# Tail of the MoE feed-forward: the gated-SiLU step of the first half of the last batch placed on GpSimd instead of VectorE

A Trainium2 kernel in raw Bass, reviewed for correctness before it was run.

## The reference

~~~python
import numpy as np
import jax
import jax.numpy as jnp
def _softmax(x, axis=-1):
    return jax.nn.softmax(x, axis=axis)
def _gelu(x):
    return jax.nn.gelu(x, approximate=True)
def _silu(x):
    return jax.nn.silu(x)
def _sigmoid(x):
    return jax.nn.sigmoid(x)
def _layernorm(x, axis=-1, eps=1e-05):
    m = jnp.mean(x, axis=axis, keepdims=True)
    v = jnp.var(x, axis=axis, keepdims=True)
    return (x - m) / jnp.sqrt(v + eps)
def _scatter_add(tgt, idx, src, axis=0):
    return tgt.at[idx].add(src)
def _segment_sum(src, seg, n):
    return jax.ops.segment_sum(src, seg, n)
kernel_name = 'mk_seq_postln_d1_jaxref_r4_98ecc4'
def setup_inputs(seed: int=0):
    np.random.seed(seed)
    _w = jnp.asarray
    def _L0_attn_setup():
        import jax, jax.numpy as jnp
        import numpy as np
        B, T, H = (4, 512, 512)
        def _wkv(time_decay, time_first, k, v):
            td = -jnp.exp(time_decay.astype(jnp.float32))
            tf = time_first.astype(jnp.float32)
            kT = jnp.swapaxes(k, 0, 1).astype(jnp.float32)
            vT = jnp.swapaxes(v, 0, 1).astype(jnp.float32)
            bd = (k.shape[0], k.shape[2])
            init = (jnp.zeros(bd, jnp.float32), jnp.zeros(bd, jnp.float32), jnp.full(bd, -1e+38, jnp.float32))
            def step(carry, kv_t):
                num, den, mx = carry
                kt, vt = kv_t
                mfo = jnp.maximum(mx, kt + tf)
                e1 = jnp.exp(mx - mfo)
                e2 = jnp.exp(kt + tf - mfo)
                out = (e1 * num + e2 * vt) / (e1 * den + e2)
                mfs = jnp.maximum(mx + td, kt)
                e1s = jnp.exp(mx + td - mfs)
                e2s = jnp.exp(kt - mfs)
                return ((e1s * num + e2s * vt, e1s * den + e2s, mfs), out)
            _, outT = jax.lax.scan(step, init, (kT, vT))
            return jnp.swapaxes(outT, 0, 1).astype(k.dtype)
        key = jax.random.key(seed)
        ks = jax.random.split(key, 10)
        s = 0.02
        return {'hidden': jax.random.normal(ks[0], (B, T, H), jnp.float32), 'time_decay': jax.random.normal(ks[1], (H,), jnp.float32), 'time_first': jax.random.normal(ks[2], (H,), jnp.float32), 'time_mix_key': jax.random.uniform(ks[3], (1, 1, H), jnp.float32), 'time_mix_value': jax.random.uniform(ks[4], (1, 1, H), jnp.float32), 'time_mix_receptance': jax.random.uniform(ks[5], (1, 1, H), jnp.float32), 'Wk': jax.random.normal(ks[6], (H, H), jnp.float32) * s, 'Wv': jax.random.normal(ks[7], (H, H), jnp.float32) * s, 'Wr': jax.random.normal(ks[8], (H, H), jnp.float32) * s, 'Wo': jax.random.normal(ks[9], (H, H), jnp.float32) * s}
    _L0_attn_in = _L0_attn_setup()
    def _L0_ffn_setup():
        import jax, jax.numpy as jnp
        import numpy as np
        H = 512
        E = 8
        K = 2
        I = 16
        key = jax.random.key(seed)
        k1, k2, k3, k4 = jax.random.split(key, 4)
        B, T = (2, 1024)
        x = jax.random.normal(k1, (B, T, H), dtype=jnp.float32)
        router_w = jax.random.normal(k2, (E, H), dtype=jnp.float32) / np.sqrt(H)
        down_w = jax.random.normal(k3, (E, I, H), dtype=jnp.float32) / np.sqrt(H)
        up_w = jax.random.normal(k4, (E, H, I), dtype=jnp.float32) / np.sqrt(I)
        return {'x': x, 'router_w': router_w, 'down_w': down_w, 'up_w': up_w}
    _L0_ffn_in = _L0_ffn_setup()
    _d = {'L0_attn_hidden': _L0_attn_in['hidden'], 'L0_attn_time_decay': _L0_attn_in['time_decay'], 'L0_attn_time_first': _L0_attn_in['time_first'], 'L0_attn_time_mix_key': _L0_attn_in['time_mix_key'], 'L0_attn_time_mix_value': _L0_attn_in['time_mix_value'], 'L0_attn_time_mix_receptance': _L0_attn_in['time_mix_receptance'], 'L0_attn_Wk': _L0_attn_in['Wk'], 'L0_attn_Wv': _L0_attn_in['Wv'], 'L0_attn_Wr': _L0_attn_in['Wr'], 'L0_attn_Wo': _L0_attn_in['Wo'], 'L0_ffn_router_w': _L0_ffn_in['router_w'], 'L0_ffn_down_w': _L0_ffn_in['down_w'], 'L0_ffn_up_w': _L0_ffn_in['up_w']}
    _x0 = _d['L0_attn_hidden']
    _d['L0_attn_hidden'] = jax.random.normal(jax.random.fold_in(jax.random.key(seed), 1), (8, 512, 512), dtype=_x0.dtype)
    del _x0
    return _d
def reference(L0_attn_hidden, L0_attn_time_decay, L0_attn_time_first, L0_attn_time_mix_key, L0_attn_time_mix_value, L0_attn_time_mix_receptance, L0_attn_Wk, L0_attn_Wv, L0_attn_Wr, L0_attn_Wo, L0_ffn_router_w, L0_ffn_down_w, L0_ffn_up_w):
    def _L0_attn_ref(hidden, time_decay, time_first, time_mix_key, time_mix_value, time_mix_receptance, Wk, Wv, Wr, Wo):
        import jax, jax.numpy as jnp
        import numpy as np
        B, T, H = (4, 512, 512)
        def _wkv(time_decay, time_first, k, v):
            td = -jnp.exp(time_decay.astype(jnp.float32))
            tf = time_first.astype(jnp.float32)
            kT = jnp.swapaxes(k, 0, 1).astype(jnp.float32)
            vT = jnp.swapaxes(v, 0, 1).astype(jnp.float32)
            bd = (k.shape[0], k.shape[2])
            init = (jnp.zeros(bd, jnp.float32), jnp.zeros(bd, jnp.float32), jnp.full(bd, -1e+38, jnp.float32))
            def step(carry, kv_t):
                num, den, mx = carry
                kt, vt = kv_t
                mfo = jnp.maximum(mx, kt + tf)
                e1 = jnp.exp(mx - mfo)
                e2 = jnp.exp(kt + tf - mfo)
                out = (e1 * num + e2 * vt) / (e1 * den + e2)
                mfs = jnp.maximum(mx + td, kt)
                e1s = jnp.exp(mx + td - mfs)
                e2s = jnp.exp(kt - mfs)
                return ((e1s * num + e2s * vt, e1s * den + e2s, mfs), out)
            _, outT = jax.lax.scan(step, init, (kT, vT))
            return jnp.swapaxes(outT, 0, 1).astype(k.dtype)
        shifted = jnp.pad(hidden, ((0, 0), (1, 0), (0, 0)))[:, :-1]
        key = hidden * time_mix_key + shifted * (1.0 - time_mix_key)
        value = hidden * time_mix_value + shifted * (1.0 - time_mix_value)
        rec = hidden * time_mix_receptance + shifted * (1.0 - time_mix_receptance)
        k = key @ Wk
        v = value @ Wv
        r = jax.nn.sigmoid(rec @ Wr)
        rwkv = _wkv(time_decay, time_first, k, v)
        return r * rwkv @ Wo
    def _L0_ffn_ref(x, router_w, down_w, up_w):
        import jax, jax.numpy as jnp
        import numpy as np
        H = 512
        E = 8
        K = 2
        I = 16
        logits = jnp.einsum('bth,eh->bte', x, router_w)
        weights = jax.nn.softmax(logits, axis=-1)
        top_w, top_idx = jax.lax.top_k(weights, K)
        topk_mask = jnp.sum(jax.nn.one_hot(top_idx, E, dtype=x.dtype), axis=-2)
        gate = weights * topk_mask
        h = jnp.einsum('bth,eih->beti', x, down_w)
        a = jax.nn.silu(h)
        expert_out = jnp.einsum('beti,ehi->beth', a, up_w)
        out = jnp.einsum('beth,bte->bth', expert_out, gate)
        return out
    x = L0_attn_hidden
    x = _layernorm(x + _L0_attn_ref(x, L0_attn_time_decay, L0_attn_time_first, L0_attn_time_mix_key, L0_attn_time_mix_value, L0_attn_time_mix_receptance, L0_attn_Wk, L0_attn_Wv, L0_attn_Wr, L0_attn_Wo), axis=-1)
    x = _layernorm(x + _L0_ffn_ref(x, L0_ffn_router_w, L0_ffn_down_w, L0_ffn_up_w), axis=-1)
    return x
_drawn_inputs = setup_inputs
def setup_inputs(seed=0):
    import zlib
    import numpy as np
    out = dict(_drawn_inputs(seed))
    spreads = {}
    factors = {'L0_attn_time_mix_key': 4.851,
     'L0_attn_time_mix_receptance': 5.471,
     'L0_attn_Wk': 3.529,
     'L0_attn_Wr': 3.493,
     'L0_attn_time_first': 3.13}
    for name, (base, spread) in spreads.items():
        noise = np.random.default_rng([zlib.crc32(name.encode()), seed]).standard_normal(out[name].shape)
        drawn = base * np.exp(spread * noise) if base else spread * noise
        out[name] = jnp.asarray(drawn.astype(out[name].dtype))
    for name, factor in factors.items():
        out[name] = (out[name] * factor).astype(out[name].dtype)
    return out
~~~

## The kernel before

This version passed the check below.

Parts that the change does not touch are left out, as marked.

~~~python
import math
from contextlib import ExitStack
import concourse.bass as bass
from concourse import mybir
F32 = mybir.dt.float32
F32R = mybir.dt.float32r
ALU = mybir.AluOpType
ACT = mybir.ActivationFunctionType
AX = mybir.AxisListType
NB, T, H = 8, 512, 512
C = H // 128
NT = T // 128
E, I = 8, 16
EI = E * I
HD = EI + E
U = NB * C
LAST = NB - 1
NEG = -1e38
EPS = 1e-5
NKT = 4
NRW = 7
CLIP = 22.0
E_CLIP = math.exp(-CLIP)
TABLES = "natural_log_exp_and_others"
def rwkv_moe_postln(nc, x, xt, vec, wk, wv, wr, wo, dr, up, tri, out):
    with ExitStack() as ctx:
        def sb(name, shape, dt=F32):
            return ctx.enter_context(nc.sbuf_tensor(name, shape, dt))
        def bank(name):
            return ctx.enter_context(nc.psum_tensor(name, [128, 512], F32))
        def sem(name):
            return ctx.enter_context(nc.semaphore(name))
        WKH, WKL = sb("WKH", [128, C, H], F32R), sb("WKL", [128, C, H], F32R)
        WVH, WVL = sb("WVH", [128, C, H], F32R), sb("WVL", [128, C, H], F32R)
        WRH, WRL = sb("WRH", [128, C, H], F32R), sb("WRL", [128, C, H], F32R)
        WOH, WOL = sb("WOH", [128, C, H], F32R), sb("WOL", [128, C, H], F32R)
        DR = sb("DR", [128, C, HD])
        UP = sb("UP", [128, H])
        IDN = sb("IDN", [128, 128])
        TRI = sb("TRI", [128, E * E])
        VEC = sb("VEC", [128, 5, C])
        CST = sb("CST", [128, 4, C])
        XT = sb("XT", [128, C, T + 1])
        XN = [sb(f"XN{i}", [128, NT, H]) for i in range(2)]
        D = sb("D", [128, C, T])
        KT = sb("KT", [128, NKT, T])
        KH, KL = sb("KH", [128, C, T], F32R), sb("KL", [128, C, T], F32R)
        VH, VL = sb("VH", [128, C, T], F32R), sb("VL", [128, C, T], F32R)
        RH, RL = sb("RH", [128, C, T], F32R), sb("RL", [128, C, T], F32R)
        M = sb("M", [128, T + 1])
        EX = sb("EX", [128, 2, T])
        NUM, DEN = sb("NUM", [128, T + 1]), sb("DEN", [128, T + 1])
        NU, DQ = sb("NU", [128, T]), sb("DQ", [128, T])
        JUNK = sb("JUNK", [128, T])
        RW = sb("RW", [128, NRW, T])
        TH, TL = sb("TH", [128, C, 128], F32R), sb("TL", [128, C, 128], F32R)
        X1T = sb("X1T", [128, C, T])
        HS = [sb(f"HS{i}", [128, NT, HD]) for i in range(2)]
        AGT = sb("AGT", [128, T])
        GS = sb("GS", [128, 3, NT * E])
        GM = sb("GM", [128, 3, NT])
        SUM1, SQ1, LV1, RS1, NM1 = (sb(n + "1", [128, 3 * NT]) for n in ("SUM", "SQ", "LV", "RS", "NM"))
        ST, MV = sb("ST", [128, 7, 6]), sb("MV", [128, 7, 2])
        SQ2, LV2, RS2 = (sb(n + "2", [128, 3 * NT]) for n in ("SQ", "LV", "RS"))
        SUMU, NMU, ZERO = sb("SUMU", [128, 1]), sb("NMU", [128, 1]), sb("ZERO", [128, 1])
        PK = [bank("PK0"), bank("PK1")]
        PV, PR = bank("PV"), bank("PR")
        PP, PH, PT, PU = bank("PP"), bank("PH"), bank("PT"), bank("PU")
        TD, NTD, CC, QB = (CST[:, i, :] for i in range(4))
# ... lines 70 to 84 left out
        STEPS = [(b, 0, NT) for b in range(LAST)] + [(LAST, 0, NT // 2), (LAST, NT // 2, NT)]
# ... lines 86 to 89 left out
        class Part:
            def __init__(self, k):
                self.b, lo, hi = STEPS[k]
                self.tiles, self.n = range(NT * self.b + lo, NT * self.b + hi), hi - lo
                tail = self.b == LAST
                hs = spare[:, 0:NT * HD].rearrange("p (n h) -> p n h", n=NT) if tail else HS[self.b % 2]
                gs = spare[:, 640:736].rearrange("p (i e) -> p i e", i=3) if tail else GS
                gm = spare[:, 768:780].rearrange("p (i n) -> p i n", i=3) if tail else GM
                s1, s2, pairs = (M, DEN, NUM) if tail else (X1T[:, 0, :], X1T[:, 1, :], X1T[:, 1, :])
                self.s1, self.s2 = (a[:, EI * lo:EI * hi] for a in (s1, s2))
                self.gt, self.eq = (pairs[:, o + E * E * lo:o + E * E * hi] for o in (0, 256))
                self.hs = hs[:, lo:hi, :]
                self.gs = [gs[:, i, E * lo:E * hi] for i in range(3)]
                self.gm = [gm[:, i, lo:hi] for i in range(3)]
                self.agt = (DQ if tail else NU if k == LAST - 1 else AGT)[:, 128 * lo:128 * hi]
                self.turned_at = ((PK[0], PH)[lo // 2] if tail else PP if k == LAST - 1 else PU)[:, 0:128 * (hi - lo)]
            def tiled(self, a):
                return a.rearrange("p (n h) -> p n h", n=self.n)
        PARTS = [Part(k) for k in range(len(STEPS))]
# ... lines 109 to 131 left out
        MEASURED = [NT * LAST + 1, NT * LAST + 2, NT * LAST + 3]
        MEASURED1 = [NT * LAST + 1, NT * LAST + 3]
        ADDED = NT * LAST + 2
        FINISHED = [ADDED, NT * LAST + 3]
# ... lines 136 to 139 left out
        def hs_at(t):
            p = PARTS[step_of(t)]
            return p.hs[:, t - p.tiles[0], :]
        FIRST, SPLIT = NT, NT * LAST
        def rw_at(u):
# ... lines 145 to 152 left out
        q = sems("vec ws00 ws01 ws02 ws10 ws11 ws12 ws20 ws21 ws22 wo dr up tri out0 out1 out2 out3 xt0 xt1 xt2 xt3 xn0 xn1 xn2 xn3 xm0 xm1 xm2 xm3 "
                 "rh rl7 woh wol wol1 th tl cm idn etd td cc hw lwk lwv lwr z0 d0 "
                 "d kt hi lo k v r kc vc rc m w rl eb ea eq den p num bb c e rr t g ln f rw "
                 "wo_ res st1 mv1 sq1 lv1 rs1 nm1 nrp tr x1t h hc gx gm gd gr gs gw gt ge gq ga gk gg "
                 "sa se sl sg sh agd agt agc up_ res2 st2 mv2 sq2 lv2 rs2 nrm2 fin upx upm upc")
        block = ctx.enter_context(nc.Block())
        SLOTS = range(U)
# ... lines 160 to 242 left out
        def _(eng):
# ... lines 244 to 370 left out
            def ffn_turn(k):
                p = PARTS[k]
                eng.wait_ge(q["agd"], k + 1)
                if k > LAST:
                    eng.wait_ge(q["res"], NT * NB)
# ... lines 376 to 383 left out
                for n in range(p.n):
                    o = slice(128 * n, 128 * n + 128)
                    last = eng.transpose(p.turned_at[:, o], p.s2[:, o], IDN[:, :])
                last.then_inc(q["agt"], 1)
            def ffn_add(t):
# ... lines 389 to 391 left out
            def ffn_up(t):
                b, n = divmod(t, NT)
                k = step_of(t)
                o = 128 * (t - PARTS[k].tiles[0])
                if t == 0:
                    eng.wait_ge(q["upc"], 1)
# ... lines 398 to 410 left out
                elif b < LAST:
                    eng.wait_ge(q["res2"], t)
                eng.matmul(up_at(t), PARTS[k].agt[:, o:o + 128], UP[:, :],
                           start=(t != ADDED), stop=True).then_inc(q["up_"], 1)
            eng.wait_ge(q["z0"], 1)
# ... lines 416 to 494 left out
        def _(eng):
# ... lines 496 to 590 left out
            def ffn_in(k):
                p = PARTS[k]
                eng.wait_ge(q["hc"], p.tiles[-1] + 1)
                eng.wait_ge(q["agd"], min(k, LAST))
                act("sa", p.tiled(p.s1), p.hs[:, :, 0:EI], ACT.Relu, bias=CLIP)
                eng.wait_ge(q["gd"], k + 1)
                act("gx", p.gs[0], p.gs[0], ACT.Exp)
                eng.wait_ge(q["sa"], k + 1)
                act("se", p.s1, p.s1, ACT.Exp, scale=-1.0)
                eng.wait_ge(q["se"], k + 1)
                act("sl", p.s1, p.s1, ACT.Ln, bias=1.0, scale=math.exp(CLIP))
                eng.wait_ge(q["sl"], k + 1)
                act("sg", p.s1, p.s1, ACT.Exp, scale=-1.0)
            def ffn_out(k):
                p = PARTS[k]
                eng.wait_ge(q["agt"], k + 1)
                if k < LAST - 1:
# ... lines 608 to 730 left out
        def _(eng):
            def scan_max(u):
                j = u % C
                eng.wait_ge(q["k"], u + 1)
                eng.wait_ge(q["w"], u)
                eng.tensor_tensor_scan(M[:, 1:T + 1], TD[:, j:j + 1].to_broadcast([128, T]), PK[u % 2][:, :], NEG,
                                       ALU.add, ALU.max).then_inc(q["m"], 1)
            def lead(u):
# ... lines 739 to 742 left out
            def scan_den(u):
                eng.wait_ge(q["eb"], u + 1)
                eng.wait_ge(q["ea"], u + 1)
                eng.wait_ge(q["e"], u)
                eng.tensor_tensor_scan(DEN[:, 1:T + 1], PK[u % 2][:, :], EX[:, 0, :], 0.0, ALU.mult, ALU.add)\
                   .then_inc(q["den"], 1)
            def value_kept(u):
                b = EX[:, 0, :]
                eng.wait_ge(q["v"], u + 1)
                eng.wait_ge(q["den"], u + 1)
                eng.tensor_tensor(b, b, PV[:, :], ALU.mult).then_inc(q["p"], 1)
            def value_now(u):
                eng.wait_ge(q["eq"], u + 1)
                eng.wait_ge(q["p"], u + 1)
                eng.tensor_tensor(PV[:, :], EX[:, 1, :], PV[:, :], ALU.mult).then_inc(q["bb"], 1)
            def scan_num(u):
                eng.wait_ge(q["p"], u + 1)
                eng.wait_ge(q["c"], u)
                eng.tensor_tensor_scan(NUM[:, 1:T + 1], PK[u % 2][:, :], EX[:, 0, :], 0.0, ALU.mult, ALU.add)\
                   .then_inc(q["num"], 1)
            def numerator(u):
# ... lines 764 to 767 left out
            def gate(u):
                eng.wait_ge(q["e"], u + 1)
                eng.wait_ge(q["t"], u + 1)
                eng.scalar_tensor_tensor(out=PR[:, :], in0=PR[:, :], scalar=E_CLIP, in1=DQ[:, :],
                                         op0=ALU.add, op1=ALU.mult).then_inc(q["g"], 1)
            def weigh(u):
                eng.wait_ge(q["f"], u + 1)
                eng.wait_ge(q["c"], u + 1)
                if u >= NRW:
# ... lines 777 to 779 left out
                    else:
                        eng.wait_ge(q["wo_"], over)
                eng.tensor_tensor(RW[:, rw_at(u), :], NU[:, :], PR[:, :], ALU.mult).then_inc(q["rw"], 1)
            def mix(b, which, c):
                if b:
# ... lines 785 to 788 left out
                    i = C * (2 * (b - 1) + which) + c
                    if i >= NKT:
                        eng.wait_ge(q["lo"], C * (3 * ((i - NKT) // (2 * C))) + (i - NKT) % (2 * C) + 1)
                if b == 1 and which == 0 and c == 3:
                    eng.wait_ge(q["k"], C)
                eng.scalar_tensor_tensor(out=full(b, which, c), in0=D[:, c, :], scalar=VEC[:, 2 + which, c:c + 1],
                                         in1=XT[:, c, 0:T], op0=ALU.mult, op1=ALU.add).then_inc(q["kt"], 1)
            def mixes(b, which, *chunks):
                if batch(b):
                    for c in chunks:
                        mix(b, which, c)
            def residual(t):
                b, n = divmod(t, NT)
                if b == LAST:
                    eng.wait_ge(q[f"xt{n}"], 16 * (NB + 1))
                else:
                    eng.wait_ge(q[f"x{'nm'[b % 2]}{n}"], 16 * (b // 2 + 1))
                eng.wait_ge(q["wo_"], t + 1)
                eng.scalar_tensor_tensor(out=xn_at(t), in0=projected_at(t), scalar=1.0, in1=xn_at(t), op0=ALU.mult,
                                         op1=ALU.add, accum_out=SUM1[:, col(t)]).then_inc(q["res"], 1)
            def residual2(t):
                eng.wait_ge(q["up_"], t + 1)
                eng.tensor_tensor(xn_at(t), up_at(t), xn_at(t), ALU.add).then_inc(q["res2"], 1)
            def moments(t):
                i = MEASURED1.index(t)
                eng.wait_ge(q["res"], t + 1)
                eng.bn_stats(ST[:, 5 + i, :], xn_at(t)).then_inc(q["st1"], 1)
                eng.wait_ge(q["st1"], i + 1)
                eng.bn_aggr(MV[:, 5 + i, :], ST[:, 5 + i, :]).then_inc(q["mv1"], 1)
            def finish(t):
                eng.wait_ge(q["rs2"], t + 1)
                eng.tensor_scalar(xn_at(t), up_at(t) if t == ADDED else xn_at(t), RS2[:, col(t)], None, ALU.mult)\
                   .then_inc(q["fin"], 1)
            def moments2(t):
                i = MEASURED.index(t)
                if t == ADDED:
                    eng.wait_ge(q["up_"], t + 1)
                else:
                    eng.wait_ge(q["res2"], t + 1 - (t > ADDED))
                eng.bn_stats(ST[:, i, :], up_at(t) if t == ADDED else xn_at(t)).then_inc(q["st2"], 1)
                eng.wait_ge(q["st2"], i + 1)
                eng.bn_aggr(MV[:, i, :], ST[:, i, :]).then_inc(q["mv2"], 1)
            def over(a, n):
                return a.unsqueeze(2).to_broadcast([128, n, E])
            def gate_scores(k):
                p = PARTS[k]
                eng.wait_ge(q["hc"], p.tiles[-1] + 1)
                eng.tensor_reduce(p.gm[0], p.hs[:, :, EI:HD], AX.X, ALU.max).then_inc(q["gm"], 1)
                eng.wait_ge(q["gm"], k + 1)
                eng.tensor_tensor(p.tiled(p.gs[0]), p.hs[:, :, EI:HD], over(p.gm[0], p.n), ALU.subtract)\
                   .then_inc(q["gd"], 1)
            def gate_top(k):
                p = PARTS[k]
                def pick(i):
                    return p.hs[:, :, EI:HD].unsqueeze(i).to_broadcast([128, p.n, E, E])
                gt, eq = (g.rearrange("p (n e f) -> p n e f", n=p.n, e=E) for g in (p.gt, p.eq))
                tri = TRI[:, :].rearrange("p (e f) -> p e f", e=E).unsqueeze(1).to_broadcast([128, p.n, E, E])
                if k == 0:
                    eng.wait_ge(q["tri"], 16)
                if k < LAST:
                    eng.wait_ge(q["agt"], k)
                eng.tensor_tensor(eq, pick(2), pick(3), ALU.is_equal).then_inc(q["ge"], 1)
                eng.tensor_tensor(gt, pick(2), pick(3), ALU.is_gt).then_inc(q["gt"], 1)
                eng.wait_ge(q["ge"], k + 1)
                eng.tensor_tensor(eq, eq, tri, ALU.mult).then_inc(q["gq"], 1)
                eng.wait_ge(q["gx"], k + 1)
                eng.tensor_reduce(p.gm[1], p.tiled(p.gs[0]), AX.X, ALU.add).then_inc(q["gs"], 1)
                eng.wait_ge(q["gq"], k + 1)
                eng.wait_ge(q["gt"], k + 1)
                eng.tensor_tensor(p.gt, p.gt, p.eq, ALU.add).then_inc(q["ga"], 1)
                eng.wait_ge(q["gs"], k + 1)
                eng.reciprocal(p.gm[2], p.gm[1]).then_inc(q["gr"], 1)
                eng.wait_ge(q["ga"], k + 1)
                eng.tensor_reduce(p.tiled(p.gs[2]), gt, AX.X, ALU.add).then_inc(q["gk"], 1)
                eng.wait_ge(q["gr"], k + 1)
                eng.tensor_tensor(p.tiled(p.gs[1]), p.tiled(p.gs[0]), over(p.gm[2], p.n), ALU.mult)\
                   .then_inc(q["gw"], 1)
                eng.wait_ge(q["gw"], k + 1)
                eng.wait_ge(q["gk"], k + 1)
                eng.scalar_tensor_tensor(out=p.gs[2], in0=p.gs[2], scalar=2.0, in1=p.gs[1],
                                         op0=ALU.is_lt, op1=ALU.mult).then_inc(q["gg"], 1)
            def silu(k):
                p = PARTS[k]
                eng.wait_ge(q["sg"], k + 1)
                eng.tensor_tensor(p.tiled(p.s1), p.tiled(p.s1), p.hs[:, :, 0:EI], ALU.mult).then_inc(q["sh"], 1)
                eng.wait_ge(q["sh"], k + 1)
                eng.wait_ge(q["gg"], k + 1)
                a, o = (s.rearrange("p (n i) -> p n i", i=I) for s in (p.s1, p.s2))
                eng.tensor_tensor(o, a, p.gs[2].unsqueeze(2).to_broadcast([128, p.n * E, I]), ALU.mult)\
                   .then_inc(q["agd"], 1)
            eng.memset(RW[:, 0, :], 0.0).then_inc(q["z0"], 1)
            eng.memset(M[:, 0:1], NEG).then_inc(q["z0"], 1)
            eng.memset(DEN[:, 0:1], 0.0).then_inc(q["z0"], 1)
            eng.memset(NUM[:, 0:1], 0.0).then_inc(q["z0"], 1)
            eng.wait_ge(q["z0"], 4)
            eng.wait_ge(q["etd"], 1)
            eng.tensor_scalar(TD, NTD, -1.0, None, ALU.mult).then_inc(q["td"], 1)
            eng.wait_ge(q["td"], 1)
            eng.tensor_tensor(CC, TD, VEC[:, 1, :], ALU.add).then_inc(q["cc"], 1)
            eng.wait_ge(q["cc"], 1)
            eng.tensor_scalar(QB, CC, -1.0, CLIP, ALU.mult, ALU.add).then_inc(q["cc"], 1)
            def difference(c):
                eng.wait_ge(q[f"xt{c}"], 16)
                if c == 1:
                    eng.wait_ge(q["cm"], 1)
                eng.tensor_tensor(D[:, c, :], XT[:, c, 1:T + 1], XT[:, c, 0:T], ALU.subtract).then_inc(q["d0"], 1)
            def low_weights(lo):
                eng.wait_ge(q["hw"], 1)
                eng.tensor_tensor(WKL[:, lo:lo + 2, :], X1T[:, lo:lo + 2, :], WKH[:, lo:lo + 2, :].bitcast(F32),
                                  ALU.subtract).then_inc(q["lwk"], 1)
            difference(1)
            mixes(0, 0, 0, 1)
            difference(3)
            mixes(0, 0, 2, 3)
            mixes(0, 1, 0, 1)
            scan_max(0)
            lead(0)
            mixes(0, 1, 2, 3)
            mixes(0, 2, 0, 1, 2, 3)
            for s in SLOTS:
                b, j = divmod(s, C)
                t2, t3 = NT * (b - 2), NT * (b - 3)
                now, past = tiles_of(s), tiles_of(s - 1)
                k = gated(s)
                scan_den(s)
                value_kept(s)
                scan_num(s)
                value_now(s)
                numerator(s)
                for t in past[1:]:
                    residual(t)
                if j == 0 and batch(b - 3):
                    residual2(t3 + 3)
                if j == 3 and s < U - 1 and batch(b - 2):
                    residual2(t2 + 1)
                if j == 1 and b:
                    mixes(b + 1, 0, 3)
                if j == 3 and b:
                    mixes(b + 1, 2, 0)
                if s == C - 1 or 8 <= s < C * LAST:
                    gate(s)
                if s < U - 1:
                    scan_max(s + 1)
                    lead(s + 1)
                if k is not None and s < U - 1:
                    gate_top(k)
                if s == 2:
                    mixes(1, 0, 3)
                if j == 2 and b:
                    mixes(b + 1, 1, 0, 1)
                if j == 3 and b:
                    mixes(b + 1, 2, 1)
                if s != C - 1 and not 8 <= s < C * LAST:
                    gate(s)
                if s == 1:
                    mixes(1, 0, 0, 1, 2)
                if j == 2:
                    mixes(b + 1, 1, *((2,) if b else (0, 1)))
                if j == 3:
                    mixes(b + 1, 2, *((2, 3) if b else (0,)))
                if s == U - 1:
                    gate_scores(LAST - 1)
                if s < 2:
                    low_weights(2 * s)
                if s == C + 1:
                    eng.wait_ge(q["woh"], 1)
                    eng.tensor_tensor(WOL[:, 2:4, :], X1T[:, 2:4, :], WOH[:, 2:4, :].bitcast(F32), ALU.subtract)\
                       .then_inc(q["wol1"], 1)
                weigh(s)
                for t in now[:1]:
                    residual(t)
                if j == 0 and b:
                    mixes(b + 1, 0, 0, 1, 2)
                if j == 2:
                    mixes(b + 1, 1, *((3,) if b else (2, 3)))
                    if s < U - 2 and batch(b - 2):
                        residual2(t2)
                if j == 3:
                    if b == 0:
                        mixes(b + 1, 2, 1, 2, 3)
                    if s < U - 1 and batch(b - 2):
                        residual2(t2 + 2)
                if k is not None and s < U - 1:
                    silu(k)
                if s < U - 2 and gated(s + 1) is not None:
                    gate_scores(gated(s + 1))
            t5, t6, t7 = (NT * (LAST - i) for i in (2, 1, 0))
            gate_top(LAST - 1)
            residual(t7)
            silu(LAST - 1)
            residual(t7 + 1)
            moments(t7 + 1)
            residual(t7 + 2)
            residual2(t5)
            residual(t7 + 3)
            moments(t7 + 3)
            residual2(t5 + 1)
            gate_scores(LAST)
            residual2(t5 + 2)
            gate_top(LAST)
            silu(LAST)
            residual2(t5 + 3)
            gate_scores(LAST + 1)
            gate_top(LAST + 1)
            silu(LAST + 1)
            for n in range(NT):
                residual2(t6 + n)
            residual2(t7)
            residual2(t7 + 1)
            moments2(t7 + 1)
            moments2(t7 + 2)
            residual2(t7 + 3)
            moments2(t7 + 3)
            for t in FINISHED:
                finish(t)
        @block.gpsimd
        def _(eng):
            def difference(b, c):
                if b == 0 and c == 0:
                    eng.wait_ge(q["cm"], 1)
                eng.wait_ge(q[f"xt{c}"], 16 * (b + 1))
                if b >= 2:
                    eng.wait_ge(q["lo"], 3 * C * (b - 2) + 2 * C + c + 1)
                eng.tensor_tensor(D[:, c, :], XT[:, c, 1:T + 1], XT[:, c, 0:T], ALU.subtract).then_inc(q["d"], 1)
            def lows(b, which, chunks=range(C)):
                hi, lo = ((KH, KL), (VH, VL), (RH, RL))[which]
                for c in chunks:
                    eng.wait_ge(q["hi"], C * (3 * (b - 1) + which) + c + 1)
                    eng.tensor_tensor(lo[:, c, :], full(b, which, c), hi[:, c, :].bitcast(F32), ALU.subtract)\
                       .then_inc(q["lo"], 1)
            def low_of_tile(t):
                b, n = divmod(t, NT)
                eng.wait_ge(q["th"], halved(t + 1))
                if t > FIRST:
                    eng.wait_ge(q["wo_"], t)
                i = NRW - C if b % 2 else 0
                eng.tensor_tensor(TL[:, :, :], RW[:, i:i + C, 128 * n:128 * n + 128], TH[:, :, :].bitcast(F32),
                                  ALU.subtract).then_inc(q["tl"], 1)
            def last_lows(*chunks):
                for c in chunks:
                    eng.wait_ge(q["rh"], c + 1)
                    eng.tensor_tensor(KL[:, c, :], RW[:, rw_at(C * LAST + c), :], KH[:, c, :].bitcast(F32), ALU.subtract)\
                       .then_inc(q["rl7"], 1)
            def denominator(u):
                eng.wait_ge(q["den"], u + 1)
                eng.wait_ge(q["eq"], u + 1)
                eng.wait_ge(q["g"], u)
                eng.tensor_tensor(DQ[:, :], DEN[:, 0:T], EX[:, 1, :], ALU.add).then_inc(q["e"], 1)
            def normalise(t):
                i = MEASURED1.index(t) if t in MEASURED1 else None
                total, scale = (SUM1[:, col(t)], -1.0 / H) if i is None else (MV[:, 5 + i, 0:1], -1.0)
                eng.wait_ge(q["rs1"], t + 1)
                eng.tensor_scalar(NM1[:, col(t)], total, RS1[:, col(t)], scale, ALU.mult, ALU.mult)\
                   .then_inc(q["nm1"], 1)
                eng.wait_ge(q["nm1"], t + 1)
                eng.tensor_scalar(xn_at(t), xn_at(t), RS1[:, col(t)], NM1[:, col(t)], ALU.mult, ALU.add)\
                   .then_inc(q["nrp"], 1)
            def normalise2(t):
                eng.wait_ge(q["rs2"], t + 1)
                eng.tensor_scalar(xn_at(t), xn_at(t), RS2[:, col(t)], ZERO[:, :], ALU.mult, ALU.add)\
                   .then_inc(q["nrm2"], 1)
            eng.memset(XT[:, :, 0:1], 0.0).then_inc(q["cm"], 1)
            eng.memset(IDN[:, :], 0.0).then_inc(q["cm"], 1)
            eng.memset(ZERO[:, :], 0.0).then_inc(q["cm"], 1)
            eng.wait_ge(q["cm"], 3)
            eng.affine_select(out=IDN[:, :], in_=IDN[:, :], compare_op=ALU.not_equal, fill=1.0, base=0,
                              pattern=[[-1, 128]], channel_multiplier=1).then_inc(q["idn"], 1)
            difference(0, 0)
            difference(0, 2)
            def low_weights(i, *blocks):
                stage, high, low, done = ((XN[0], WVH, WVL, "lwv"), (XN[1], WRH, WRL, "lwr"))[i - 1]
                eng.wait_ge(q["hw"], i + 1)
                for j in blocks:
                    o = slice(128 * j, 128 * j + 128)
                    eng.tensor_tensor(low[:, :, o], stage[:, :, o], high[:, :, o].bitcast(F32), ALU.subtract)\
                       .then_inc(q[done], 1)
            for s in SLOTS:
                b, j = divmod(s, C)
                t2, t3 = NT * (b - 2), NT * (b - 3)
                now, past = tiles_of(s), tiles_of(s - 1)
                denominator(s)
                for t in now[:1] if s == U - 3 else []:
                    low_of_tile(t)
                for t in past[1:]:
                    normalise(t)
                if s == U - 1:
                    last_lows(2)
                if C <= s < 2 * C - 2:
                    low_weights(2, s - C + 1)
                if j == 0 and batch(b + 1):
                    for c in range(C):
                        difference(b + 1, c)
                if s == 1:
                    low_weights(1, *range(C))
                if j == 0 and batch(b - 3):
                    normalise2(t3 + 2)
                if j == 2 and batch(b + 1):
                    lows(b + 1, 0)
                if s == 2 * C - 2:
                    low_weights(2, C - 1)
                if j == 3 and batch(b + 1):
                    lows(b + 1, 1, range(2, C))
                if s == 3:
                    low_weights(2, 0)
                if j == 3 and batch(b - 2) and s < U - 1:
                    normalise2(t2)
                if j == 3 and batch(b + 1):
                    lows(b + 1, 2)
                for t in now[:1] if j == 3 and b < LAST else []:
                    low_of_tile(t + 1)
                for t in now[1:]:
                    low_of_tile(t)
                for t in now[:1]:
                    normalise(t)
                for t in now[:1] if j < 3 and 1 < b < LAST else []:
                    low_of_tile(t + 1)
                if j == 2 and batch(b + 1):
                    lows(b + 1, 1, range(2))
                if s == C + 1:
                    eng.wait_ge(q["woh"], 1)
                    eng.tensor_tensor(WOL[:, 0:2, :], X1T[:, 0:2, :], WOH[:, 0:2, :].bitcast(F32), ALU.subtract)\
                       .then_inc(q["wol"], 1)
                if j == 0 and batch(b - 3):
                    normalise2(t3 + 3)
                if j == 3 and batch(b - 2) and s < U - 1:
                    normalise2(t2 + 1)
                if s == 2 * C:
                    eng.wait_ge(q["upx"], 1)
                    eng.tensor_scalar(NMU[:, :], SUMU[:, :], -1.0 / H, None, ALU.mult).then_inc(q["upm"], 1)
                    eng.wait_ge(q["upm"], 1)
                    eng.tensor_scalar(UP[:, :], UP[:, :], NMU[:, :], None, ALU.add).then_inc(q["upc"], 1)
                if s == U - 2:
                    last_lows(0, 1)
            t5, t6, t7 = (NT * (LAST - i) for i in (2, 1, 0))
            last_lows(3)
            for n in range(NT - 1):
                normalise(t7 + n)
            normalise2(t5)
            normalise(t7 + 3)
            for t in range(t5 + 1, NT * NB):
                if t not in FINISHED:
                    normalise2(t)
def kernel(L0_attn_hidden, L0_attn_time_decay, L0_attn_time_first, L0_attn_time_mix_key,
           L0_attn_time_mix_value, L0_attn_time_mix_receptance, L0_attn_Wk, L0_attn_Wv, L0_attn_Wr,
           L0_attn_Wo, L0_ffn_router_w, L0_ffn_down_w, L0_ffn_up_w):
    import numpy as np
    import concourse.bacc as bacc
    from concourse.bass_utils import run_bass_kernel_spmd
    x = np.ascontiguousarray(L0_attn_hidden)
    rows = [np.asarray(a).reshape(C, 128) for a in
            (L0_attn_time_decay, L0_attn_time_first, L0_attn_time_mix_key, L0_attn_time_mix_value,
             L0_attn_time_mix_receptance)]
    down = np.asarray(L0_ffn_down_w).reshape(EI, H)
    arrays = {
        "x": x,
        "xt": np.ascontiguousarray(x.transpose(0, 2, 1)),
        "vec": np.ascontiguousarray(np.stack(rows).transpose(2, 0, 1)),
        "wk": np.ascontiguousarray(L0_attn_Wk),
        "wv": np.ascontiguousarray(L0_attn_Wv),
        "wr": np.ascontiguousarray(L0_attn_Wr),
        "wo": np.ascontiguousarray(L0_attn_Wo),
        "dr": np.ascontiguousarray(np.concatenate([down, np.asarray(L0_ffn_router_w)]).T),
        "up": np.ascontiguousarray(np.asarray(L0_ffn_up_w).transpose(0, 2, 1).reshape(EI, H)),
        "tri": np.broadcast_to(np.tril(np.ones((E, E), np.float32), -1).reshape(1, E * E), (128, E * E)).copy(),
    }
    nc = bacc.Bacc("TRN2", target_bir_lowering=False, num_devices=1)
    args = [nc.dram_tensor("in_" + n, a.shape, mybir.dt.from_np(a.dtype), kind="ExternalInput").ap()
            for n, a in arrays.items()]
    out = nc.dram_tensor("out_0", (NB, T, H), F32, kind="ExternalOutput").ap()
    rwkv_moe_postln(nc, *args, out)
    r = run_bass_kernel_spmd(nc, [{"in_" + n: a for n, a in arrays.items()}], core_ids=[0])
    return r.results[0]["out_0"]
~~~

## The change

At the end of the kernel VectorE carries residuals, moments, gating and the SiLU products of the last batch's two half-batch parts, while GpSimd has only normalisations left. The change gives the two SiLU multiplies of part `LAST` to GpSimd, after `normalise(t7 + 3)`, and keeps part `LAST + 1` on VectorE. The GpSimd copy of `silu` uses the same operands, waits and semaphores, so the consumers on TensorE and ScalarE stay as they were. VectorE can then go straight from `gate_top(LAST)` to `residual2(t5 + 3)` and the second part's gating.

~~~diff
--- before.py
+++ after.py
@@ -985,9 +985,8 @@
             residual2(t5 + 1)
             gate_scores(LAST)
             residual2(t5 + 2)
             gate_top(LAST)
-            silu(LAST)
             residual2(t5 + 3)
             gate_scores(LAST + 1)
             gate_top(LAST + 1)
             silu(LAST + 1)
@@ -1015,8 +1014,17 @@
                 for c in chunks:
                     eng.wait_ge(q["hi"], C * (3 * (b - 1) + which) + c + 1)
                     eng.tensor_tensor(lo[:, c, :], full(b, which, c), hi[:, c, :].bitcast(F32), ALU.subtract)\
                        .then_inc(q["lo"], 1)
+            def silu(k):
+                p = PARTS[k]
+                eng.wait_ge(q["sg"], k + 1)
+                eng.tensor_tensor(p.tiled(p.s1), p.tiled(p.s1), p.hs[:, :, 0:EI], ALU.mult).then_inc(q["sh"], 1)
+                eng.wait_ge(q["sh"], k + 1)
+                eng.wait_ge(q["gg"], k + 1)
+                a, o = (s.rearrange("p (n i) -> p n i", i=I) for s in (p.s1, p.s2))
+                eng.tensor_tensor(o, a, p.gs[2].unsqueeze(2).to_broadcast([128, p.n * E, I]), ALU.mult)\
+                   .then_inc(q["agd"], 1)
             def low_of_tile(t):
                 b, n = divmod(t, NT)
                 eng.wait_ge(q["th"], halved(t + 1))
                 if t > FIRST:
@@ -1124,8 +1132,9 @@
             for n in range(NT - 1):
                 normalise(t7 + n)
             normalise2(t5)
             normalise(t7 + 3)
+            silu(LAST)
             for t in range(t5 + 1, NT * NB):
                 if t not in FINISHED:
                     normalise2(t)
 def kernel(L0_attn_hidden, L0_attn_time_decay, L0_attn_time_first, L0_attn_time_mix_key,
~~~

## The check

The check is the build for the chip, then a run in the instruction-level simulator with its race detector on. The run must end, and the outputs must be finite and agree with the reference within bounds. The ways it can end:

A. it passes
B. a data race: two accesses to the same memory (SBUF, PSUM or DRAM) that nothing orders, a PSUM bank conflict among them
C. a semaphore race: a wait that different increments can meet, or an increment or clear that is not ordered with a wait and can change what the wait sees
D. deadlock or hang: instructions wait on each other for ever, whether the build finds the cycle, the simulator stops, or the run times out
E. NaN or inf turns up in an output or on the way
F. wrong values: finite, but they differ from the reference by more than the check allows
G. a read of memory that was never written or still holds another tile's data, or an access out of bounds
H. the build refuses the kernel: no space, an operand or instruction that the hardware rules do not allow, or a check of the builder such as low-precision accumulation
I. the chip stops the program with an error

## The review, before the run

With `LAST = 7`, `STEPS` has nine parts. Part 7 is tiles 28–29 and part 8 is tiles 30–31. `silu(7)` now runs on GpSimd and `silu(8)` on VectorE.

**Semaphores `sh` and `agd` (least trusted).** Before the change every increment of both came from VectorE in program order. The n-th increment therefore belonged to part n-1, and `wait_ge(q["sh"], k + 1)` and `wait_ge(q["agd"], k + 1)` named one event. Now increments 8 and 9 come from two engines.

- `sh` stands at 7 after part 6. GpSimd increments it and waits for 8. VectorE's `silu(8)` also increments it. If VectorE's increment comes first, GpSimd's wait for 8 is met before its own first product has landed, and its second multiply may read unfinished `p.s1`.
- `agd` stands at 7. TensorE's `ffn_turn(7)` waits for 8 and then transposes `DEN[:, 0:256]`. VectorE's `silu(8)` waits for `sh >= 9`, so both first products are done. Nothing there covers GpSimd's second multiply, so the eighth `agd` can be VectorE's while `DEN[:, 0:256]` is still being written.

**Does anything order the two `silu` calls?**
- `silu(8)` begins with `wait_ge(q["sg"], 9)`. ScalarE's `ffn_in(8)` waits for `hc >= 32`, `gd >= 9` and `agd >= min(8, 7) = 7`. The `min` means it does not ask for part 7's `agd`.
- `hc >= 32` depends on `normalise(31)`, which GpSimd issues before `silu(LAST)`. That chain forks before the moved call and does not order it.
- `gate_top` waits for `agt` only when `k < LAST`.
- An edge would exist, for example, if hidden code put `ffn_out(7)` before `ffn_in(8)` on ScalarE. The separate `turned_at` banks (`PK[0]` and `PH`) and the `min(k, LAST)` suggest the two parts are meant to overlap.

In likely timing GpSimd goes first, since part 8 still needs transposes, projections and five activations. A detector working from ordering does not accept that. Elsewhere the visible code gives each engine its own semaphore for split work: `d`/`d0`, `wol`/`wol1`, `nrm2`/`fin`.

**Totals.** `sh` and `agd` still reach 9. VectorE's wait for `sh >= 9` needs both engines and cannot pass early, and `ffn_turn(8)` needs both `agd` increments.

**Deadlock.** Ahead of `silu(7)`, GpSimd waits for `rs2 >= 21` and `rs1 >= 32`. Their VectorE sources, `residual2(t5)` and `moments(t7 + 3)`, come before `gate_scores(LAST)`. A cycle needs ScalarE to place `ffn_out(7)` ahead of those statistics, which is unlikely though hidden. The later `residual2` calls for batches 5 and 6 need `up_` from parts 5 and 6 only.

**Buffers.**
- `p.s1` is `M[:, 0:256]`. Its ScalarE writer is covered by `sg >= 8`, a semaphore whose visible increments stay on ScalarE.
- `p.gs[2]` is written by VectorE and covered by `gg >= 8`, whose increments are all VectorE's.
- `p.hs` was written before the Relu that leads to `sg`.
- `p.s2` is `DEN[:, 0:256]`. GpSimd's `denominator(31)` already waited for `den >= 32`, so the old scan write is ordered.
- Part 8 uses columns 256:512 of `M` and `DEN` and other slices of `spare` and `NUM`, so the two parts do not overlap.

**Operand rules.** The PSUM page of the Trainium skill says GpSimd cannot reach PSUM. `M`, `DEN`, `hs` and `gs` are SBUF; `spare` must be, since it is indexed past 512 fp32 columns. The shapes `[128, 2, 128]` and `[128, 16, 16]` with a broadcast are ordinary. The dependent GpSimd multiply has a semaphore wait.

**Numerics.** The operation is the same fp32 product, so values do not change if the order holds. There is no new source of NaN and no uninitialised read.

The fault expected is a wait that either engine's increment can satisfy, at `sh >= 8` on GpSimd or `agd >= 8` on TensorE.

A 15%, B 7%, C 70%, D 4%, E 0.5%, F 2%, G 0.5%, H 0.5%, I 0.5%

Forecast: C

## The result

The version failed with a semaphore race.

~~~text
SemaphoreRace: DVE (I-5826) increments semaphore 205:s_sh from 8 to 9 and is not ordered after Pool (I-6521)'s wait for it >= 8, which can be met by Pool (I-6519) (incremented it to 8) and also by this update: on hardware the wait may pass after either.
~~~

## The repair

A later version passed the same check. Against the failing version:

~~~diff
--- before.py
+++ after.py
@@ -863,18 +863,20 @@
                 eng.wait_ge(q["gr"], k + 1)
                 eng.tensor_tensor(p.tiled(p.gs[1]), p.tiled(p.gs[0]), over(p.gm[2], p.n), ALU.mult)\
                    .then_inc(q["gw"], 1)
                 eng.wait_ge(q["gw"], k + 1)
                 eng.wait_ge(q["gk"], k + 1)
                 eng.scalar_tensor_tensor(out=p.gs[2], in0=p.gs[2], scalar=2.0, in1=p.gs[1],
                                          op0=ALU.is_lt, op1=ALU.mult).then_inc(q["gg"], 1)
             def silu(k):
                 p = PARTS[k]
+                if k > LAST:
+                    eng.wait_ge(q["agd"], k)
                 eng.wait_ge(q["sg"], k + 1)
                 eng.tensor_tensor(p.tiled(p.s1), p.tiled(p.s1), p.hs[:, :, 0:EI], ALU.mult).then_inc(q["sh"], 1)
                 eng.wait_ge(q["sh"], k + 1)
                 eng.wait_ge(q["gg"], k + 1)
                 a, o = (s.rearrange("p (n i) -> p n i", i=I) for s in (p.s1, p.s2))
                 eng.tensor_tensor(o, a, p.gs[2].unsqueeze(2).to_broadcast([128, p.n * E, I]), ALU.mult)\
                    .then_inc(q["agd"], 1)
             eng.memset(RW[:, 0, :], 0.0).then_inc(q["z0"], 1)
             eng.memset(M[:, 0:1], NEG).then_inc(q["z0"], 1)
~~~

## Why

**The fault.** The failing version runs `silu(LAST)` on GpSimd and leaves `silu(LAST + 1)` on VectorE. Both use the same counters: `.then_inc(q["sh"], 1)` on the first multiply and `.then_inc(q["agd"], 1)` on the second. Nothing orders VectorE's first multiply after GpSimd's wait on `sh`.

**The arithmetic.** `LAST` is 7. Parts 0 to 6 run on VectorE and leave `sh` at 7.

- GpSimd's first multiply of part 7 raises `sh` to 8. The message calls it Pool I-6519. GpSimd then waits through `eng.wait_ge(q["sh"], k + 1)`, which is `sh >= 8`, named as I-6521.
- VectorE's first multiply of part 8 also adds one. In the simulated order it raised the count from 8 to 9; the message calls it DVE I-5826.

If the VectorE increment came first, it would raise 7 to 8. GpSimd's wait would then be met before its own product had completed. That is the message: the wait "can be met by Pool (I-6519) (incremented it to 8) and also by this update".

The waits before VectorE's first multiply do not close this. It starts behind `eng.wait_ge(q["sg"], k + 1)`, and ScalarE's `ffn_in(8)` waits for `agd` at `min(k, LAST)`, which is 7. Parts of the ScalarE and TensorE code are left out, but the report itself shows that no hidden edge puts I-5826 behind I-6521.

**The same fault on `agd`.** TensorE's `ffn_turn(7)` waits for `agd >= 8` and then transposes `DEN[:, 0:256]`. VectorE's second multiply of part 8 waits for `sh >= 9` and its own `gg >= 9`. Of GpSimd's `silu(LAST)`, this requires only the first multiply. So the eighth `agd` could be VectorE's, while GpSimd is still writing `DEN[:, 0:256]`. The message does not name this counter, and whether the detector would have reported it next is not run.

**The repair.** Two lines in VectorE's `silu` remove the fault:

`if k > LAST:`
`eng.wait_ge(q["agd"], k)`

For `k = 8` this is `agd >= 8`. Seven increments come from VectorE's parts 0 to 6. VectorE's own next `agd` increment lies after this wait in its program, so only GpSimd's second multiply of part 7 can supply the eighth. That multiply is behind GpSimd's `sh >= 8` wait. VectorE's `sh` increment is therefore always ordered after the wait it could have met.

The same wait fixes `agd`. VectorE's increment to 9 can come only after GpSimd's increment to 8, so TensorE's wait for 8 means that part 7's product is written. This is a real ordering between the two engines and more than a silencing of the check. It costs overlap: VectorE's part-8 multiplies now stand behind both GpSimd multiplies of part 7.

The repair adds no deadlock. GpSimd's `silu(LAST)` needs `gg >= 8` from VectorE's `gate_top(LAST)`, which stands before `silu(LAST + 1)` in VectorE's code, and the repaired version ran to the end. The repair has no other lines, and the move to GpSimd itself stays.

**Not settled.** The single message does not show which order a chip would usually take. Giving part 7 its own semaphores might also work; that is not run.

## On a chip

By the code it could do harm: if VectorE's increment came first, TensorE could transpose `DEN[:, 0:256]` before GpSimd's second multiply landed, giving wrong values for tiles 28 and 29. GpSimd would have to lag behind part 8's whole chain for that, and no chip run is shown. For the `sh` wait alone harm is less certain: the Trainium skill's "GPSIMD Engine Reference" warns of stale reads when a Pool instruction reads partitions another core wrote, but these multiplies stay within each core's own partitions.

## The review in hindsight

The review forecast C and named the pair in the message: VectorE's `sh` increment against GpSimd's wait for 8. The deciding step was to count both semaphores to 7 after part 6 and see that "increments 8 and 9 come from two engines". It then looked for an ordering edge instead of trusting the likely timing, and found that `min(k, LAST)` gives 7, so part 8's activations do not wait for part 7's product.

It also found the `agd` ambiguity, which the message does not mention but the repair's wait covers as well. It rightly kept open that left-out code could hold an edge; the report closes that for `sh`.

One unproved step: "`hc >= 32` depends on `normalise(31)`" is stated as fact, though the lines that produce `hc` are left out. The conclusion does not rest on it.

## What to carry to other kernels

When one call of a repeated step moves to another engine, recheck every counting semaphore that the step increments. A threshold such as `k + 1` stands for part `k` as long as each part increments once and no later part's increment can come before part `k`'s. For each wait, ask which engine's increment could be the one that meets it, and look for a wait that puts the later increment after the earlier one. Such a wait on the second engine, here for the first engine's last increment of the step, was enough to pass the check.
